# A change to a kernel

A Trainium2 kernel in raw Bass. Each change is traced through the code before it is run; then its result is given, and at the end why.

## The inputs

The reference program's inputs, by name, type and shape:

~~~text
x: float32 [8, 128, 128]
ctx_2048: float32 [8, 128, 256]
itok_Bx1_68_817: int32 [8, 1]
L0_attn_ln_gamma: float32 [128]
L0_attn_ln_beta: float32 [128]
L0_attn_Wq: float32 [128, 1024]
L0_attn_Wk: float32 [128, 1024]
L0_attn_Wv: float32 [128, 1024]
L0_attn_Wo: float32 [1024, 128]
L0_xattn_b: float32 [128]
L0_ffn_router_w: float32 [8, 128]
L0_ffn_gate_w: float32 [8, 256, 128]
L0_ffn_up_w: float32 [8, 256, 128]
L0_ffn_down_w: float32 [8, 128, 256]
~~~

## The kernel

This version passes the check below. Parts that the changes do not touch are left out, as marked.

~~~python
from contextlib import ExitStack
import concourse.bass as bass
from concourse import mybir
F32 = mybir.dt.float32
F32R = mybir.dt.float32r
BF16 = mybir.dt.bfloat16
F16 = mybir.dt.float16
I32 = mybir.dt.int32
ALU = mybir.AluOpType
ACT = mybir.ActivationFunctionType
AX_X = mybir.AxisListType.X
SIZE = {F32: 4, F32R: 4, BF16: 2, F16: 2, I32: 4}
P = 128
B = 8
D = 128
H = 16
DH = 64
HU = 4
UB = H // HU
NU = B * UB
GB = 2
NG = B // GB
TG = H // 2
NT = NG * TG
XH = D // H
PARTS = 3
KROWS = PARTS * PARTS * XH
KMAX = KROWS + 2 * PARTS
KALL = KMAX + PARTS
VC = PARTS * XH + 1
EPS = 1e-5
E = 8
FI = 256
NTOK = B * P
NF = NG * E
PT_LAG, PV_LAG = 2, 3
TAIL = UB - 1 + PV_LAG
XLEAD = 2 * UB
XS = NU - XLEAD
ST_LAG = XLEAD
PX_LAG = ST_LAG + 2
XTAIL = UB - 1 + PX_LAG
X2T = XTAIL + 4
ROUTE = XTAIL + 6
SX_ALT = XLEAD + 2 * (TAIL - UB + 1)
EL_DVE = 16
W0 = NU - UB
F0 = NU + UB * 2
STEPS = F0 + NF + 3
assert UB * (GB - 1) + X2T + 1 < XLEAD + 2 * (F0 - NU)
def x_items(n):
    if n < XS:
        return ()
    return (n - XS,) if n < NU else (XLEAD + 2 * (n - NU), XLEAD + 2 * (n - NU) + 1)
def mask_parts():
    import numpy as np
    rest, out = np.float32(-1e12), []
    for _ in range(PARTS):
        top = np.array([rest], np.float32).view(np.uint32) & np.uint32(0xFFFF0000)
        out.append(float(top.view(np.float32)[0]))
        rest = np.float32(rest - np.float32(out[-1]))
    assert rest == 0
    return out
def decoder_layer(nc, x_in, ctx_in, seq_len, gamma, beta, wq, wk, wv, wo, key_bias, router_w, gate_w, up_w,
                  down_w, out):
    stack = ExitStack()
    with stack:
        sem = lambda name: stack.enter_context(nc.semaphore(name))
        KB = 1024
        base = (nc.sbuf_base + 63) // 64 * 64
        ARENA = 207 * KB
        stack.enter_context(nc.sbuf_tensor("arena", [P, ARENA // 4 + 16], F32))
        def at(name, kb, shape, dt=F32):
            n = SIZE[dt]
            for size in shape[1:]:
                n *= size
            assert kb * KB + n <= ARENA, name
            return nc.alloc_sbuf_tensor_at(name, shape, dt, offset=base + int(kb * KB))
        def shelf(kb, end):
            cur = [kb * KB]
            def put(name, shape, dt=F32):
                n = SIZE[dt]
                for size in shape[1:]:
                    n *= size
                t = nc.alloc_sbuf_tensor_at(name, shape, dt, offset=base + cur[0])
                cur[0] += (n + 31) // 32 * 32
                assert cur[0] <= end * KB, name
                return t
            return put
        X = at("X", 0, [P, B, D])
# ... lines 91 to 94 left out
        CV = at("CV", 16, [P, B, D])
        QP = at("QP", 20, [P, H, NTOK], BF16)
        KP = at("KP", 52, [P, H, NTOK], BF16)
# ... lines 98 to 103 left out
        VP = at("VP", 180, [P, 3, HU * D])
        EX = at("EX", 186, [P, 3, HU * P])
        PTs = at("PTs", 192, [P, 3, HU * P])
        WK = at("WK", 132, [P, H * DH])
        WQ = at("WQ", 136, [P, H * DH])
        WV = at("WV", 140, [P, H * DH])
        WKT = at("WKT", 144, [P, 8, D])
        WVT = at("WVT", 164, [P, 8, D])
        WQBD = at("WQBD", 168, [P, 8, 2, D])
        WOBD = at("WOBD", 186, [P, 8, 2, D])
        XHAT = at("XHAT", 20, [P, B, D])
        XTF = at("XTF", 24, [D, NTOK])
        put = shelf(52, 84)
        CK = put("CK", [P, B, D])
        CKT = put("CKT", [P, B, D])
        KR = put("KR", [D, P])
        KT = put("KT", [D, 2, PARTS, P], BF16)
        BROW = put("BROW", [1, P])
        BRES = put("BRES", [1, P])
        BPT = put("BPT", [1, PARTS, P], BF16)
        SLI = put("SLI", [B, 1], I32)
        SLF = put("SLF", [B, 1])
        KIX = put("KIX", [B, P])
        MPT = put("MPT", [B, PARTS, P], BF16)
        put = shelf(116, 132)
        XV = put("XV", [P, B, H, VC], BF16)
        E32 = put("E32", [P, 2, HU * P])
        PXS = put("PXS", [P, 2, H, VC])
        NMX2 = put("NMX2", [P, 2, H])
        MXT = put("MXT", [H, 2, PARTS, P], BF16)
        MR = put("MR", [H, P])
        WTE = put("WTE", [P, GB, E])
        EH = at("EH", 172, [P, 4, HU * P], F16)
        EL = at("EL", 176, [P, 4, HU * P], F16)
        WH = [at("WGh", 148, [D, E, FI], F32R), at("WUh", 132, [D, E, FI], F32R)]
        WL = [at("WGl", 156, [D, E, FI], F32R), at("WUl", 140, [D, E, FI], F32R)]
        WD = at("WD", 164, [P, E, 2, D])
        GRAW = at("GRAW", 84, [P, 2 * E, D])
        URAW = at("URAW", 92, [P, 2 * E, D])
        DRAW = at("DRAW", 100, [P, E, 2, P])
        X2Th = at("X2Th", 84, [D, NG, GB * P], F32R)
        X2Tl = at("X2Tl", 88, [D, NG, GB * P], F32R)
        SG = at("SG", 92, [P, 2, 2, GB * P])
        HT = at("HT", 96, [P, 2, 2, GB * P])
        Z = at("Z", 100, [P, B, D])
        OUT = at("OUT", 104, [P, B, D])
        put = shelf(108, 116)
        LG, PR, EQ, HOT1, HOT2, WT = (put(n, [P, NG, GB, E]) for n in ("LG", "PR", "EQ", "HOT1", "HOT2", "WT"))
        ROWS = put("ROWS", [P, 8, GB])
        NUM = put("NUM", [P, D])
        XR = put("XR", [P, H])
        put = shelf(198, 207)
        ID = put("ID", [P, P])
        ONES = put("ONES", [P, P], BF16)
        Y = put("Y", [P, 2, D])
        QT = put("QT", [P, 2, PARTS, P], BF16)
        QR = put("QR", [D, P])
        QTN = put("QTN", [P, D])
        GBC = put("GBC", [P, 2])
        HALF = put("HALF", [P, B])
        NMX = put("NMX", [P, 4, HU])
        SUM = put("SUM", [P, 4, HU])
        RCP = put("RCP", [P, 4, HU])
        BST = put("BST", [P, B, 6])
        BMV = put("BMV", [P, B, 2])
        VE = put("VE", [P, B])
        RS = put("RS", [P, B])
        TST = put("TST", [P, 6])
        TMV = put("TMV", [P, 2, 2])
        TVE = put("TVE", [P, 2])
        TRS = put("TRS", [P, 2])
        RW = put("RW", [D, E])
        RWh = put("RWh", [D, E], F32R)
        RWl = put("RWl", [D, E], F32R)
        bank = [stack.enter_context(nc.psum_tensor(f"bank{i}", [P, 512], F32)) for i in range(8)]
        T_BANK, V_BANK, S_BANK, PT_BANK, ACC = 0, 1, (2, 3), 4, 6
        G_BANK, U_BANK, ST_BANK, PX_BANK, SX_BANK, Y_BANK = 0, 1, (2, 3), 4, 5, 6
        sx_bank = lambda x: bank[Y_BANK] if SX_ALT <= x < SX_ALT + 12 and x % 2 else bank[SX_BANK]
        TURNED = bank[7][:, 0:P]
        MX_T = bank[7][0:H, P:2 * P]
        ROUTER = bank[7][:, 2 * P:2 * P + GB * E]
        dram = lambda name, shape, dt: nc.dram_tensor(name, shape, dt, kind="Internal").ap()
        k_rows = dram("k_rows", [PARTS, PARTS, XH * H, NTOK], BF16)
        q_rows = dram("q_rows", [B, PARTS, PARTS, XH * H, P], BF16)
        m_rows = dram("m_rows", [B, PARTS * H, P], BF16)
# ... lines 189 to 203 left out
        m_out = [sem(f"m_out{b}") for b in range(B)]
        m_in = [sem(f"m_in{b}") for b in range(B)]
# ... lines 206 to 210 left out
        def due(n, first, every, count):
            i, off = divmod(n - first, every)
            return i if off == 0 and 0 <= i < count else None
        k_step = lambda b: 2 * b + 3
        q_step = lambda b: UB * b + TAIL + 2
        by_dve = lambda m: m < EL_DVE and m % 2 == 1
        def el_done(m):
            mine = by_dve(m)
            return s["el_dve" if mine else "el_pool"], sum(by_dve(i) == mine for i in range(m + 1))
        @block.sync
        def _(sp):
# ... lines 222 to 235 left out
            def keys_out(b):
                sp.wait_ge(s["kt_done"], b + 1)
                for i in range(PARTS):
                    sp.dma_start(k_rows[i].rearrange("j r k -> r j k")[:, :, b * P:(b + 1) * P],
                                 KT[:, b % 2, :, :]).then_inc(k_out[b % 2], 16)
            def queries(b):
                sp.wait_ge(s["qt_done"], b + 1)
                for j in range(PARTS):
                    sp.dma_start(q_rows[b].rearrange("i j r q -> j r i q")[j], QT[:, b % 2, :, :]).then_inc(q_out[b], 16)
                sp.wait_ge(q_out[b], 16 * PARTS)
                sp.dma_start(QP[0:KROWS, :, b * P:(b + 1) * P],
                             q_rows[b].rearrange("i j (d h) q -> (i j d) h q", h=H)).then_inc(q_in[b], 16)
            def keys_in():
                for i in range(2):
                    sp.wait_ge(k_out[i], 16 * PARTS * B // 2)
                sp.wait_ge(s["rows_out"], 32)
                sp.dma_start(KP[0:KROWS, :, :],
                             k_rows.rearrange("i j (d h) k -> (i j d) h k", h=H)).then_inc(s["kp_in"], 16)
                sp.dma_start(KP[KROWS:KROWS + PARTS, :, :].rearrange("r h (b k) -> r (h b) k", k=P),
                             bias_rows[:, None, :].broadcast_to([PARTS, H * B, P])).then_inc(s["kp_in"], 16)
                for b in range(B):
                    sp.dma_start(KP[KROWS + PARTS:KMAX, :, b * P:(b + 1) * P],
                                 mask_rows[b, :, None, :].broadcast_to([PARTS, H, P])).then_inc(s["kp_in"], 16)
                sp.dma_start(KP[KMAX:KALL, :, :].rearrange("r h (b k) -> r (h b) k", k=P),
                             ONES[0:PARTS, None, :].broadcast_to([PARTS, H * B, P])).then_inc(s["kp_in"], 16)
            sp.wait_ge(s["ones_ready"], 1)
            sp.wait_ge(s["xtl_done"], 2)
            sp.dma_start(QP[KROWS:KMAX, :, :].rearrange("r h (b q) -> r (h b) q", q=P),
                         ONES[0:KMAX - KROWS, None, :].broadcast_to([KMAX - KROWS, H * B, P])).then_inc(s["one_rows"], 16)
            for n in range(STEPS):
                if (b := due(n, k_step(0), 2, B)) is not None:
                    keys_out(b)
                    if b == B - 1:
                        keys_in()
                if (b := due(n, q_step(0), UB, B)) is not None:
                    queries(b)
                if n == TG * (NG - 1):
                    sp.wait_ge(s["t_full"], NT)
                    sp.dma_start(GRAW[:, :, :], gate_w.rearrange("e (c p) h -> p (e c) h", p=P)).then_inc(s["gate_in"], 16)
                    sp.dma_start(URAW[:, :, :], up_w.rearrange("e (c p) h -> p (e c) h", p=P)).then_inc(s["up_in"], 16)
                if n == NU + 2:
                    sp.wait_ge(s["v_full"], NU)
                    sp.dma_start(DRAW[:, :, :, :], down_w.rearrange("e h (c i) -> h e c i", c=2)).then_inc(s["down_in"], 16)
                for x in x_items(n):
                    if (b := due(x, UB, UB, B)) is not None:
                        sp.wait_ge(s["mt_done"], b + 1)
                        sp.dma_start(m_rows[b].rearrange("(p h) q -> h p q", h=H), MXT[:, b % 2, :, :]).then_inc(m_out[b], 16)
                        sp.wait_ge(m_out[b], 16)
                        sp.dma_start(QP[KMAX:KALL, :, b * P:(b + 1) * P],
                                     m_rows[b].rearrange("(p h) q -> p h q", h=H)).then_inc(m_in[b], 16)
                if (grp := due(n, F0 + E + 1, E, NG)) is not None:
                    for b in range(GB * grp, GB * grp + GB):
                        sp.wait_ge(s["out_ready"], b + 1)
                        sp.dma_start(out[b], OUT[:, b, :]).then_inc(s["stored"], 16)
            sp.wait_ge(s["stored"], 16 * B)
        @block.gpsimd
        def _(pool):
            g = nc.gpsimd
            chain = [0]
            def link(ins):
                chain[0] += 1
                ins.then_inc(s["pool_link"], 1)
                pool.wait_ge(s["pool_link"], chain[0])
# ... lines 299 to 319 left out
            def deviation(i):
                pool.wait_ge(s["var_ready"], i + 1)
                g.tensor_tensor(TRS[:, i % 2:i % 2 + 1], TVE[:, i % 2:i % 2 + 1], HALF[:, 0:1],
                                ALU.pow).then_inc(s["rstd_ready"], 1)
            for n in range(STEPS):
                if (b := due(n, TAIL, UB, B)) is not None:
                    deviation(b)
                if n < NU:
                    pool.wait_ge(s["sum_recip"], n + 1)
                    e = EX[:, n % 3, :].rearrange("q (h k) -> q h k", h=HU)
# ... lines 330 to 334 left out
                if n == XS:
                    pool.wait_ge(s["s_full"], TG * (NG - 1))
                    g.memset(XV[:, :, :, VC - 1:VC].rearrange("k b h c -> k (b h) c"), 1.0)
                    g.iota(WTE[:, :, :], pattern=[[0, GB], [-1, E]], base=E, channel_multiplier=0,
                           allow_small_or_imprecise_dtypes=True).then_inc(s["consts"], 1)
                for x in x_items(n):
                    if (b := due(x, UB, UB, B)) is not None:
                        pool.wait_ge(s["mxr_done"], b + 1)
                        link(g.tensor_copy(MXT[:, b % 2, 1, :], MR[:, :]))
                        g.tensor_tensor(MXT[:, b % 2, 2, :], MR[:, :], MXT[:, b % 2, 1, :], ALU.subtract).then_inc(s["mt_done"], 1)
                    m = x - ST_LAG
                    if 0 <= m < NU and not by_dve(m):
# ... lines 347 to 351 left out
                    if (b := due(x, XTAIL, UB, B)) is not None:
# ... lines 353 to 358 left out
                        link(g.tensor_tensor(num, num, part(0), ALU.add))
                    if (b := due(x, XTAIL + 1, UB, B)) is not None:
                        num = NUM[:, :].rearrange("q (h d) -> q h d", h=H)
                        pool.wait_ge(s["num_done"], b + 1)
# ... lines 363 to 366 left out
                        g.tensor_tensor(Y[:, b % 2, :], NUM[:, :], X1[:, b, :], ALU.add).then_inc(s["sums_added"], 1)
                    if (b := due(x, XTAIL + 2, UB, B)) is not None:
                        deviation(B + b)
                if (grp := due(n, F0 + E + 1, E, NG)) is not None:
                    pool.wait_ge(s["last_var"], grp + 1)
                    gb = slice(GB * grp, GB * grp + GB)
                    g.tensor_tensor(RS[:, gb], VE[:, gb], HALF[:, gb], ALU.pow).then_inc(s["last_rstd"], 1)
        @block.scalar
        def _(act):
# ... lines 376 to 380 left out
            def setup(i, out_ap, then):
                act.wait_ge(s["setup_full"], i + 1)
                a.activation(out_ap, sbank(i)[:, :], ACT.Copy).then_inc(then, 1)
            def t_high(t):
                grp, pair = divmod(t, TG)
                act.wait_ge(s["t_full"], t + 1)
                b_ = bank[t % 2] if t < TG else bank[T_BANK]
                a.activation(Th[:, grp % 2, :, 2 * pair:2 * pair + 2, :].rearrange("d b h k -> d h b k"),
                             b_[:, :].rearrange("d (h b k) -> d h b k", h=2, b=GB), ACT.Copy).then_inc(s["th_done"], 1)
            for i in range(2):
                setup(K0 + i, WKT[:, 4 * i:4 * i + 4, :], set_done[K0 + i])
            for i in range(2):
                act.wait_ge(s["xtf_done"], i + 1)
                a.activation(XTh[:, 512 * i:512 * i + 512], XTF[:, 512 * i:512 * i + 512], ACT.Copy).then_inc(s["xth_done"], 1)
            for i in range(4):
                setup(M0 + i, Mh[:, 4 * i:4 * i + 4, :], s["mh_done"])
            for i in range(2):
                setup(WV0 + i, WVT[:, 4 * i:4 * i + 4, :], set_done[WV0 + i])
            for i in range(4):
                t_high(2 * i)
                t_high(2 * i + 1)
                setup(O0 + i, Vh[:, 4 * i:4 * i + 4, :], s["oh_done"])
            values = lambda p: XV[:, :, :, p * XH:(p + 1) * XH].rearrange("k b h d -> k (b h) d")
            raw_values = CV[:, :, :].rearrange("k b (h d) -> k (b h) d", h=H)
            for n in range(STEPS):
                if n in (XS + 1, XS + 3):
                    part = (n - XS) // 2
                    if part:
                        act.wait_ge(s["v0_left"], 1)
                    else:
                        act.wait_ge(s["cv_in"], 16)
                        act.wait_ge(s["s_full"], TG * (NG - 1))
                    a.activation(values(part), raw_values, ACT.Copy).then_inc(s["value_part"], 1)
                if n + TG < NT:
                    t_high(n + TG)
                if n < NU:
                    act.wait_ge(s["max_done"], n + 1)
                    if n >= 3:
                        act.wait_ge(s["pt_full"], n - 2)
                    for j in range(HU):
                        ins = a.activation(EX[:, n % 3, j * P:(j + 1) * P], bank[S_BANK[n % 2]][:, j * P:(j + 1) * P],
                                           ACT.Exp, bias=NMX[:, n % 4, j:j + 1], accum_out=SUM[:, n % 4, j:j + 1])
                    ins.then_inc(s["exp_done"], 1)
                k = n - PT_LAG
                if 0 <= k < NU:
                    act.wait_ge(s["v_full"], k + 1)
                    if k >= 3:
                        act.wait_ge(s["pv_full"], k - 2)
                    a.activation(VP[:, k % 3, :], bank[V_BANK][:, :], ACT.Copy).then_inc(s["v_done"], 1)
                if (b := due(n, k_step(0), 2, B)) is not None:
                    act.wait_ge(s["kt_full"], b + 1)
                    if b >= 2:
                        act.wait_ge(k_out[b % 2], 16 * PARTS * (b // 2))
                    a.activation(KT[:, b % 2, 0, :], TURNED, ACT.Copy).then_inc(s["kh_done"], 1)
                if (b := due(n, q_step(0), UB, B)) is not None:
                    act.wait_ge(s["qt_full"], b + 1)
                    if b >= 2:
                        act.wait_ge(q_out[b - 2], 16 * PARTS)
                    a.activation(QT[:, b % 2, 0, :], TURNED, ACT.Copy, scale=float(XH) ** -0.5).then_inc(s["qh_done"], 1)
                f = n - F0
                if 0 <= f < NF:
                    act.wait_ge(s["g_full"], f + 1)
                    if f >= 2:
                        act.wait_ge(s["hu_done"], f - 1)
                    a.activation(SG[:, f % 2, :, :].rearrange("i c t -> i (c t)"), bank[G_BANK][:, :],
                                 ACT.Tanh, scale=0.5).then_inc(s["tanh_done"], 1)
                for x in x_items(n):
                    if (b := due(x, UB, UB, B)) is not None:
                        act.wait_ge(s["mt_full"], b + 1)
                        if b >= 2:
                            act.wait_ge(m_out[b - 2], 16)
                        a.activation(MXT[:, b % 2, 0, :], MX_T, ACT.Copy).then_inc(s["mxh_done"], 1)
                    if (b := due(x, XTAIL, UB, B)) is not None:
                        act.wait_ge(s["px_full"], UB * b + UB)
                        if b >= 2:
                            act.wait_ge(s["sums_added"], b - 1)
                            act.wait_ge(s["num_done"], b - 1)
                        a.activation(PXS[:, b % 2, :, :].rearrange("q h c -> q (h c)"), bank[PX_BANK][:, 0:H * VC],
                                     ACT.Copy).then_inc(s["px_read"], 1)
                    m = x - ST_LAG
                    if 0 <= m < NU:
                        act.wait_ge(s["st_full"], m + 1)
                        if m >= 4:
# ... lines 464 to 466 left out
                        if m == 0:
                            act.wait_ge(s["s_full"], NU)
                        a.activation(EH[:, m % 4, :], bank[ST_BANK[m % 2]][:, :], ACT.Exp).then_inc(s["eh_done"], 1)
                        a.activation(E32[:, m % 2, :], bank[ST_BANK[m % 2]][:, :], ACT.Exp).then_inc(s["e32_done"], 1)
                    if (b := due(x, X2T, UB, B)) is not None:
                        act.wait_ge(s["x2t_full"], b + 1)
                        grp, half = divmod(b, GB)
                        if b == 0:
                            act.wait_ge(s["w_full"], UB)
                        a.activation(X2Th[:, grp, half * P:(half + 1) * P], TURNED, ACT.Copy).then_inc(s["x2h_done"], 1)
                    if (grp := due(x, UB * (GB - 1) + ROUTE, UB * GB, NG)) is not None:
                        act.wait_ge(s["router_read"], grp + 1)
                        a.activation(PR[:, grp, :, :], LG[:, grp, :, :], ACT.Exp).then_inc(s["route_exp"], 1)
                    if x == x_items(n)[0] and (w := due(n, W0, 1, 3 * UB)) is not None:
                        act.wait_ge(s["w_full"], w + 1)
                        es = slice(2 * (w % 4), 2 * (w % 4) + 2)
                        if w < 8:
                            a.activation(WH[w // 4][:, es, :], bank[T_BANK][:, :].rearrange("h (e i) -> h e i", e=2),
                                         ACT.Copy).then_inc(s["wh_done"], 1)
                        else:
                            a.activation(WD[:, es, :, :], bank[T_BANK][:, :].rearrange("i (e c h) -> i e c h", e=2, c=2),
                                         ACT.Copy, scale=0.5).then_inc(s["w_done"], 1)
        @block.vector
        def _(dve):
            v = nc.vector
            chain = [0]
            def mark(ins):
                chain[0] += 1
                ins.then_inc(s["dve_link"], 1)
            def link(ins):
                mark(ins)
                dve.wait_ge(s["dve_link"], chain[0])
# ... lines 499 to 528 left out
            def low_weights(i, item, high, low_):
                hs = slice(4 * i, 4 * i + 4)
                v.tensor_tensor(low_[:, hs, :], sbank(item)[:, :].rearrange("p (h d) -> p h d", h=4),
                                high[:, hs, :].bitcast(F32), ALU.subtract).then_inc(set_done[item], 1)
            def t_low(t):
                grp, pair = divmod(t, TG)
                dve.wait_ge(s["th_done"], t + 1)
                b_ = bank[t % 2] if t < TG else bank[T_BANK]
                to = lambda T: T[:, grp % 2, :, 2 * pair:2 * pair + 2, :].rearrange("d b h k -> d h b k")
                v.tensor_tensor(to(Tl), b_[:, :].rearrange("d (h b k) -> d h b k", h=2, b=GB), to(Th).bitcast(F32),
                                ALU.subtract).then_inc(s["tl_done"], 1)
# ... lines 540 to 548 left out
            v.tensor_copy(RWh[:, :], RW[:, :]).then_inc(s["rw_split"], 1)
            dve.wait_ge(s["rw_split"], 1)
            v.tensor_tensor(RWl[:, :], RW[:, :], RWh[:, :].bitcast(F32), ALU.subtract).then_inc(s["rw_split"], 1)
# ... lines 552 to 554 left out
            def statistics(i, y):
                link(v.bn_stats(TST[:, :], y))
                link(v.bn_aggr(TMV[:, i % 2, :], TST[:, :]))
                v.tensor_scalar(TVE[:, i % 2:i % 2 + 1], TMV[:, i % 2, 1:2], EPS, None, ALU.add).then_inc(s["var_ready"], 1)
            def normalise(i, to, y):
                dve.wait_ge(s["rstd_ready"], i + 1)
                return v.tensor_scalar(to, y, TMV[:, i % 2, 0:1], TRS[:, i % 2:i % 2 + 1], ALU.subtract, ALU.mult)
            def route(grp, part):
                q = grp
                row = lambda i: ROWS[:, i, :]
                wide = lambda i: ROWS[:, i, :, None].broadcast_to([P, GB, E])
                pr, eq, lg = PR[:, q, :, :], EQ[:, q, :, :], LG[:, q, :, :]
                hots = HOT1[:, q, :, :], HOT2[:, q, :, :]
                dve.wait_ge(s["dve_link"], chain[0])
                if part == 0:
                    dve.wait_ge(s["router_full"], GB * (grp + 1))
                    router = ROUTER.rearrange("t (b e) -> t b e", b=GB)
                    link(v.tensor_reduce(row(0), router, axis=AX_X, op=ALU.max))
                    v.tensor_tensor(lg, router, wide(0), ALU.subtract).then_inc(s["router_read"], 1)
                elif part == 1:
                    dve.wait_ge(s["route_exp"], grp + 1)
                    link(v.tensor_reduce(row(1), pr, axis=AX_X, op=ALU.add))
                    link(v.reciprocal(row(2), row(1)))
                    mark(v.tensor_tensor(pr, pr, wide(2), ALU.mult))
                elif part in (2, 3):
                    k = part - 2
                    src = lg if k else pr
                    dve.wait_ge(s["consts"], 1)
                    link(v.tensor_reduce(row(3 + k), src, axis=AX_X, op=ALU.max))
                    link(v.tensor_tensor(eq, src, wide(3 + k), ALU.is_equal))
                    link(v.tensor_tensor(eq, eq, WTE[:, :, :], ALU.mult))
                    link(v.tensor_reduce(row(5), eq, axis=AX_X, op=ALU.max))
                    if k == 0:
                        link(v.tensor_tensor(hots[0], eq, wide(5), ALU.is_equal))
                        mark(v.scalar_tensor_tensor(lg, hots[0], -2.0, pr, ALU.mult, ALU.add))
                    else:
                        mark(v.tensor_tensor(hots[1], eq, wide(5), ALU.is_equal))
                else:
                    mark(v.tensor_tensor(row(6), row(3), row(4), ALU.add))
                    link(v.tensor_tensor(eq, hots[0], hots[1], ALU.add))
                    mark(v.reciprocal(row(7), row(6)))
                    link(v.tensor_tensor(eq, eq, pr, ALU.mult))
                    v.tensor_tensor(WT[:, q, :, :], eq, wide(7), ALU.mult).then_inc(s["weights_ready"], 1)
            def scores_max(x):
                b, u = unit(x)
                if u == 0 and b >= 2:
                    dve.wait_ge(s["mt_full"], b - 1)
                dve.wait_ge(s["sx_full"], x + 1)
                v.tensor_reduce(NMX2[:, b % 2, HU * u:HU * u + HU],
                                sx_bank(x)[:, :].rearrange("q (h k) -> q h k", h=HU),
                                axis=AX_X, op=ALU.max, negate=True).then_inc(s["maxx_done"], 1)
            def x_item(x):
                m = x - ST_LAG - 1
                if 0 <= m < NU and by_dve(m):
                    dve.wait_ge(s["e32_done"], m + 1)
                    if m >= 4:
                        dve.wait_ge(s["px_full"], m - 3)
                    v.tensor_tensor(EL[:, m % 4, :], E32[:, m % 2, :], EH[:, m % 4, :],
                                    ALU.subtract).then_inc(s["el_dve"], 1)
                if 0 <= x < NU:
                    scores_max(x)
                if (b := due(x, UB, UB, B)) is not None:
                    dve.wait_ge(s["mxh_done"], b + 1)
                    if b:
                        dve.wait_ge(s["mt_done"], b)
                    v.tensor_tensor(MR[:, :], MX_T, MXT[:, b % 2, 0, :], ALU.subtract).then_inc(s["mxr_done"], 1)
                if (b := due(x, XTAIL + 1, UB, B)) is not None:
                    dve.wait_ge(s["px_read"], b + 1)
                    if b:
                        dve.wait_ge(s["sums_added"], b)
                    v.reciprocal(XR[:, :], PXS[:, b % 2, :, VC - 1]).then_inc(s["num_done"], 1)
                if (b := due(x, XTAIL + 2, UB, B)) is not None:
                    dve.wait_ge(s["sums_added"], b + 1)
                    statistics(B + b, Y[:, b % 2, :])
                if (b := due(x, XTAIL + 3, UB, B)) is not None:
                    normalise(B + b, X2[:, b, :], Y[:, b % 2, :]).then_inc(s["x2_normed"], 1)
                if (b := due(x, X2T + 1, UB, B)) is not None:
                    grp, half = divmod(b, GB)
                    dve.wait_ge(s["x2h_done"], b + 1)
                    c = slice(half * P, (half + 1) * P)
                    v.tensor_tensor(X2Tl[:, grp, c], TURNED, X2Th[:, grp, c].bitcast(F32),
                                    ALU.subtract).then_inc(s["x2l_done"], 1)
                for part in range(5):
                    if (grp := due(x, UB * (GB - 1) + ROUTE + part, UB * GB, NG)) is not None:
                        route(grp, part)
            for n in range(STEPS):
                if n < NU:
                    dve.wait_ge(s["s_full"], n + 1)
                    v.tensor_reduce(NMX[:, n % 4, :], bank[S_BANK[n % 2]][:, :].rearrange("q (h k) -> q h k", h=HU),
                                    axis=AX_X, op=ALU.max, negate=True).then_inc(s["max_done"], 1)
                if n + TG < NT:
                    t_low(n + TG)
                k = n - PT_LAG
                if 0 <= k < NU:
                    dve.wait_ge(s["pt_full"], k + 1)
                    if k >= 3:
                        dve.wait_ge(s["pv_full"], k - 2)
                    v.tensor_copy(PTs[:, k % 3, :], bank[PT_BANK][:, :]).then_inc(s["pt_done"], 1)
                if (b := due(n, TAIL + 1, UB, B)) is not None:
                    normalise(b, X1[:, b, :], Y[:, b % 2, :])
# ... lines 655 to 658 left out
                if (b := due(n, TAIL, UB, B)) is not None:
# ... lines 660 to 662 left out
                    statistics(b, Y[:, b % 2, :])
                if (b := due(n, q_step(0), UB, B)) is not None:
                    dve.wait_ge(s["qh_done"], b + 1)
                    v.scalar_tensor_tensor(QR[:, :], TURNED, float(XH) ** -0.5, QT[:, b % 2, 0, :], ALU.mult,
                                           ALU.subtract).then_inc(s["q_read"], 1)
                    dve.wait_ge(s["q_read"], b + 1)
                    link(v.tensor_copy(QT[:, b % 2, 1, :], QR[:, :]))
                    v.tensor_tensor(QT[:, b % 2, 2, :], QR[:, :], QT[:, b % 2, 1, :], ALU.subtract).then_inc(s["qt_done"], 1)
                if (b := due(n, k_step(0), 2, B)) is not None:
# ... lines 672 to 674 left out
                    v.tensor_tensor(KR[:, :], TURNED, KT[:, b % 2, 0, :], ALU.subtract).then_inc(s["kr_done"], 1)
                if n in (XS + 1, XS + 3):
                    part = (n - XS) // 2
                    dve.wait_ge(s["value_part"], part + 1)
                    values = lambda p: XV[:, :, :, p * XH:(p + 1) * XH].rearrange("k b h d -> k (b h) d")
                    raw_values = CV[:, :, :].rearrange("k b (h d) -> k (b h) d", h=H)
                    v.tensor_tensor(values(2) if part else raw_values, raw_values, values(part),
                                    ALU.subtract).then_inc(s["vparts_ready" if part else "v0_left"], 1)
                if n < NU:
                    dve.wait_ge(s["exp_done"], n + 1)
                    v.reciprocal(RCP[:, n % 4, :], SUM[:, n % 4, :]).then_inc(s["sum_recip"], 1)
                items = x_items(n)
                f = n - F0
                if 0 <= f < NF:
                    dve.wait_ge(s["tanh_done"], f + 1)
                    gated = SG[:, f % 2, :, :].rearrange("i c t -> i (c t)")
                    v.scalar_tensor_tensor(gated, gated, 1.0, bank[G_BANK][:, :], ALU.add, ALU.mult).then_inc(s["gated"], 1)
                if items:
                    x_item(items[0])
                if (w := due(n, W0, 1, 2 * UB)) is not None:
                    dve.wait_ge(s["wh_done"], w + 1)
                    es = slice(2 * (w % 4), 2 * (w % 4) + 2)
                    v.tensor_tensor(WL[w // 4][:, es, :], bank[T_BANK][:, :].rearrange("h (e i) -> h e i", e=2),
                                    WH[w // 4][:, es, :].bitcast(F32), ALU.subtract).then_inc(s["w_done"], 1)
                if 0 <= f < NF:
                    dve.wait_ge(s["gated"], f + 1)
                    dve.wait_ge(s["u_full"], f + 1)
                    if f >= 2:
                        dve.wait_ge(s["dn_full"], f - 1)
                    v.tensor_tensor(HT[:, f % 2, :, :].rearrange("i c t -> i (c t)"), bank[U_BANK][:, :], gated,
                                    ALU.mult).then_inc(s["hu_done"], 1)
                if items[1:]:
                    x_item(items[1])
                f = n - F0 - 1
                if 0 <= f < NF:
# ... lines 710 to 720 left out
                    ins.then_inc(s["y_acc"], 1)
                if (grp := due(n, F0 + E, E, NG)) is not None:
                    dve.wait_ge(s["y_acc"], E * (grp + 1))
                    bs = range(GB * grp, GB * grp + GB)
# ... lines 725 to 730 left out
                    v.tensor_scalar(VE[:, bs[0]:bs[0] + GB], BMV[:, bs[0]:bs[0] + GB, 1], EPS, None,
                                    ALU.add).then_inc(s["last_var"], 1)
                if (grp := due(n, F0 + E + 1, E, NG)) is not None:
                    dve.wait_ge(s["last_rstd"], grp + 1)
                    for b in range(GB * grp, GB * grp + GB):
# ... lines 736 to 738 left out
        def _(pe):
            mm = nc.tensor.matmul
            turn = nc.tensor.transpose
            def split_mm(out_ap, ah, al, bh, bl):
                mm(out_ap, ah, bh, start=True, stop=False)
                mm(out_ap, ah, bl, start=False, stop=False)
                return mm(out_ap, al, bh, start=False, stop=True)
            pe.wait_ge(s["ident"], 1)
            def room(i):
                if i >= 4:
                    j = i - 4
                    if X0 <= j < X0 + 2:
                        pe.wait_ge(s["xtf_done"], j - X0 + 1)
                    else:
                        pe.wait_ge(set_done[j], 1)
            def transposes(i, src):
                room(i)
                for j in range(4):
                    ins = turn(sbank(i)[:, j * P:(j + 1) * P], src(j), ID[:, :])
                ins.then_inc(s["setup_full"], 1)
            def weight_product(i0, i, wt, bd):
                room(i0 + i)
                for j in range(2):
                    c = 2 * i + j
                    ins = mm(sbank(i0 + i)[:, 2 * D * j:2 * D * (j + 1)], wt[:, c, :],
                             bd[:, c, :, :].rearrange("p j d -> p (j d)"), start=True, stop=True)
                ins.then_inc(s["setup_full"], 1)
            def t_product(t):
                grp, pair = divmod(t, TG)
                pe.wait_ge(s["xtl_done"], grp // 2 + 1)
                if t < TG:
                    b_ = bank[t % 2]
                    pe.wait_ge(set_done[M0 + pair // 2], 1)
                    if t >= 2:
                        pe.wait_ge(s["tl_done"], t - 1)
                else:
                    b_ = bank[T_BANK]
                    pe.wait_ge(s["tl_done"], t)
                c = slice(grp * GB * P, (grp + 1) * GB * P)
                for j in range(2):
                    h = 2 * pair + j
                    ins = split_mm(b_[:, GB * P * j:GB * P * (j + 1)], Mh[:, h, :], Ml[:, h, :], XTh[:, c], XTl[:, c])
                ins.then_inc(s["t_full"], 1)
            def x_item(n, x):
                if (b := due(x, UB, UB, B)) is not None:
                    pe.wait_ge(s["maxx_done"], UB * (b + 1))
                    if b:
                        pe.wait_ge(s["mxr_done"], b)
                    pe.wait_ge(s["q_read"], sum(q_step(i) <= n for i in range(B)))
                    x2_before = sum(UB * i + X2T < x for i in range(B))
                    if x2_before:
                        pe.wait_ge(s["x2l_done"], x2_before)
                        if x2_before // GB:
                            pe.wait_ge(s["router_read"], x2_before // GB)
                    turn(MX_T, NMX2[:, b % 2, :], ID[:, :]).then_inc(s["mt_full"], 1)
                if 0 <= x < NU:
                    b, u = unit(x)
                    c = slice(b * P, (b + 1) * P)
                    if x == 0:
                        pe.wait_ge(s["kp_in"], 16 * (3 + B))
                        pe.wait_ge(s["one_rows"], 16)
                        pe.wait_ge(set_done[15], 1)
                    elif SX_ALT < x <= SX_ALT + 12:
# ... lines 802 to 807 left out
                    for j in range(HU):
                        h = HU * u + j
                        ins = mm(sx_bank(x)[:, j * P:(j + 1) * P], QP[0:KMAX, h, c], KP[0:KMAX, h, c], start=True, stop=True)
                    ins.then_inc(s["sx_full"], 1)
                m = x - ST_LAG
                if 0 <= m < NU:
                    b, u = unit(m)
                    c = slice(b * P, (b + 1) * P)
                    if m < 2:
                        pe.wait_ge(s["exp_done"], NU - 1 + m)
                    else:
                        pe.wait_ge(s["e32_done"], m - 1)
                    pe.wait_ge(m_in[b], 16)
                    for j in range(HU):
                        h = HU * u + j
                        ins = mm(bank[ST_BANK[m % 2]][:, j * P:(j + 1) * P], KP[0:KALL, h, c], QP[0:KALL, h, c], start=True, stop=True)
                    ins.then_inc(s["st_full"], 1)
                m = x - PX_LAG
                if 0 <= m < NU:
                    b, u = unit(m)
                    pe.wait_ge(*el_done(m))
                    if u == 0:
# ... lines 830 to 834 left out
                        else:
                            pe.wait_ge(s["pt_done"], NU)
                    for j in range(HU):
                        h = HU * u + j
# ... lines 839 to 841 left out
                    ins.then_inc(s["px_full"], 1)
                if (b := due(x, X2T, UB, B)) is not None:
                    pe.wait_ge(s["x2_normed"], b + 1)
                    pe.wait_ge(s["mxr_done"], sum(UB * (i + 1) <= x for i in range(B)))
                    if b:
                        pe.wait_ge(s["x2l_done"], b)
                        if b // GB:
                            pe.wait_ge(s["router_read"], b // GB)
                    else:
                        pe.wait_ge(s["q_read"], B)
                    turn(TURNED, X2[:, b, :], ID[:, :]).then_inc(s["x2t_full"], 1)
                if (b := due(x, X2T + 2, UB, B)) is not None:
                    grp, half = divmod(b, GB)
                    pe.wait_ge(s["x2l_done"], b + 1)
                    pe.wait_ge(s["rw_split"], 2)
                    if grp:
                        pe.wait_ge(s["router_read"], grp)
                    c = slice(half * P, (half + 1) * P)
                    split_mm(ROUTER[:, half * E:(half + 1) * E], X2Th[:, grp, c], X2Tl[:, grp, c],
                             RWh[:, :], RWl[:, :]).then_inc(s["router_full"], 1)
            def expert_in(f, gu):
                grp, e = divmod(f, E)
                if e == 0:
                    pe.wait_ge(s["x2l_done"], GB * (grp + 1))
                if f == 0:
                    pe.wait_ge(s["w_done"], 3 * UB)
                    pe.wait_ge(s["v_done"], NU)
                else:
                    pe.wait_ge(s["hu_done" if gu else "gated"], f)
                for i in range(2):
                    ic = slice(i * P, (i + 1) * P)
                    ins = split_mm(bank[(G_BANK, U_BANK)[gu]][:, i * GB * P:(i + 1) * GB * P], WH[gu][:, e, ic],
                                   WL[gu][:, e, ic], X2Th[:, grp, :], X2Tl[:, grp, :])
                ins.then_inc(s["u_full" if gu else "g_full"], 1)
# ... lines 876 to 899 left out
            for n in range(STEPS):
                if n < NU:
                    b, u = unit(n)
                    c = slice(b * P, (b + 1) * P)
                    grp = b // GB
                    if n < 2:
                        pe.wait_ge(set_done[12 + n], 1)
                    else:
                        pe.wait_ge(s["exp_done"], n - 1)
                    pe.wait_ge(s["tl_done"], TG * grp + 2 * u + 2)
                    t_of = lambda T: T[:, grp % 2, b % GB, HU * u:HU * u + HU, :].rearrange("d h k -> d (h k)")
                    split_mm(bank[S_BANK[n % 2]][:, :], XTh[:, c], XTl[:, c], t_of(Th), t_of(Tl)).then_inc(s["s_full"], 1)
                if n + TG < NT:
                    t_product(n + TG)
                k = n - PT_LAG
                if 0 <= k < NU:
                    b, u = unit(k)
                    c = slice(b * P, (b + 1) * P)
                    if k == 0:
                        pe.wait_ge(s["tl_done"], TG)
                    else:
                        pe.wait_ge(s["v_done"], k)
# ... lines 922 to 932 left out
                k = n - PV_LAG
                if 0 <= k < NU:
                    b, u = unit(k)
                    pe.wait_ge(s["pt_done"], k + 1)
                    pe.wait_ge(s["v_done"], k + 1)
                    if u == 0 and b:
                        pe.wait_ge(s["y_added"], b)
                    for j in range(HU):
                        ins = mm(bank[ACC][:, 0:D], PTs[:, k % 3, j * P:(j + 1) * P], VP[:, k % 3, j * D:(j + 1) * D],
                                 start=u == 0 and j == 0, stop=u == UB - 1 and j == HU - 1)
                    ins.then_inc(s["pv_full"], 1)
                if (b := due(n, k_step(0), 2, B)) is not None:
                    if b:
                        pe.wait_ge(s["kr_done"], b)
                    else:
                        pe.wait_ge(s["ck_turned"], 1)
                    q_before = sum(q_step(i) < n for i in range(B))
                    if q_before:
                        pe.wait_ge(s["q_read"], q_before)
                    turn(TURNED, CKT[:, b, :], ID[:, :]).then_inc(s["kt_full"], 1)
                if (b := due(n, q_step(0), UB, B)) is not None:
                    pe.wait_ge(s["x_normed"], b + 1)
                    pe.wait_ge(s["kr_done"], sum(k_step(i) <= n for i in range(B)))
                    if b:
                        pe.wait_ge(s["q_read"], b)
                    mx_before = sum(UB * (i + 1) < (x_items(n) or (0,))[0] for i in range(B))
                    if mx_before:
                        pe.wait_ge(s["mxr_done"], mx_before)
                    turn(TURNED, QTN[:, :], ID[:, :]).then_inc(s["qt_full"], 1)
                items = x_items(n)
                f = n - F0
                if 0 <= f < NF:
                    expert_in(f, 0)
                if items:
                    x_item(n, items[0])
                if (w := due(n, W0, 1, 3 * UB)) is not None:
                    if w == 0:
                        pe.wait_ge(s["tl_done"], NT)
                    else:
                        pe.wait_ge(s["w_done"], w)
                    pe.wait_ge(s[("gate_in", "up_in", "down_in")[w // 4]], 16)
                    for j in range(4):
                        if w < 8:
# ... lines 976 to 980 left out
                if 0 <= f < NF:
                    expert_in(f, 1)
                if items[1:]:
                    x_item(n, items[1])
                f = n - F0 - 1
                if 0 <= f < NF:
# ... lines 987 to 998 left out
_INS = ["x", "ctx_2048", "itok_Bx1_68_817", "L0_attn_ln_gamma", "L0_attn_ln_beta", "L0_attn_Wq", "L0_attn_Wk",
        "L0_attn_Wv", "L0_attn_Wo", "L0_xattn_b", "L0_ffn_router_w", "L0_ffn_gate_w", "L0_ffn_up_w", "L0_ffn_down_w"]
def kernel(**inputs):
# ... lines 1002 to 1006 left out
    for name in _INS:
        a = np.ascontiguousarray(inputs[name])
        arrays[f"in_{name}"] = a
        args.append(nc.dram_tensor(f"in_{name}", a.shape, mybir.dt.from_np(a.dtype), kind="ExternalInput").ap())
    args.append(nc.dram_tensor("out_0", (B, P, D), F32, kind="ExternalOutput").ap())
# ... lines 1012 to 1015 left out
~~~

## The check

Each version is built for the chip and then run in the instruction-level simulator with its race detector on. The run must end, and the outputs must be finite and agree with the reference within bounds. A version can fail by a data race, a semaphore race, a deadlock, NaN or inf, wrong values, a read of memory that it has not written, or a refusal by the build. The simulator fills memory that was never written with NaN and refuses most reads of bytes that still belong to an earlier tile.

## Change 1, to the kernel above

~~~diff
--- before.py
+++ after.py
@@ -40,8 +40,8 @@
 ST_LAG = XLEAD
 PX_LAG = ST_LAG + 2
 XTAIL = UB - 1 + PX_LAG
-X2T = XTAIL + 4
-ROUTE = XTAIL + 6
+X2T = XTAIL + 5
+ROUTE = XTAIL + 8
 SX_ALT = XLEAD + 2 * (TAIL - UB + 1)
 EL_DVE = 16
 W0 = NU - UB
@@ -279,10 +279,8 @@
                 for x in x_items(n):
                     if (b := due(x, UB, UB, B)) is not None:
                         sp.wait_ge(s["mt_done"], b + 1)
-                        sp.dma_start(m_rows[b].rearrange("(p h) q -> h p q", h=H), MXT[:, b % 2, :, :]).then_inc(m_out[b], 16)
-                        sp.wait_ge(m_out[b], 16)
-                        sp.dma_start(QP[KMAX:KALL, :, b * P:(b + 1) * P],
-                                     m_rows[b].rearrange("(p h) q -> p h q", h=H)).then_inc(m_in[b], 16)
+                        for p in range(PARTS):
+                            sp.dma_start(QP[KMAX + p:KMAX + p + 1, :, b * P:(b + 1) * P], MXT[0:H, b % 2, p, :]).then_inc(m_in[b], 16)
                 if (grp := due(n, F0 + E + 1, E, NG)) is not None:
                     for b in range(GB * grp, GB * grp + GB):
                         sp.wait_ge(s["out_ready"], b + 1)
@@ -400,6 +398,12 @@
                 t_high(2 * i)
                 t_high(2 * i + 1)
                 setup(O0 + i, Vh[:, 4 * i:4 * i + 4, :], s["oh_done"])
+            def maxima_high(x):
+                if (b := due(x, UB, UB, B)) is not None:
+                    act.wait_ge(s["mt_full"], b + 1)
+                    if b >= 2:
+                        act.wait_ge(m_in[b - 2], 16 * PARTS)
+                    a.activation(MXT[:, b % 2, 0, :], MX_T, ACT.Copy).then_inc(s["mxh_done"], 1)
             values = lambda p: XV[:, :, :, p * XH:(p + 1) * XH].rearrange("k b h d -> k (b h) d")
             raw_values = CV[:, :, :].rearrange("k b (h d) -> k (b h) d", h=H)
             for n in range(STEPS):
@@ -413,6 +417,8 @@
                     a.activation(values(part), raw_values, ACT.Copy).then_inc(s["value_part"], 1)
                 if n + TG < NT:
                     t_high(n + TG)
+                if XS <= n < NU:
+                    maxima_high(n - XS)
                 if n < NU:
                     act.wait_ge(s["max_done"], n + 1)
                     if n >= 3:
@@ -445,11 +451,8 @@
                     a.activation(SG[:, f % 2, :, :].rearrange("i c t -> i (c t)"), bank[G_BANK][:, :],
                                  ACT.Tanh, scale=0.5).then_inc(s["tanh_done"], 1)
                 for x in x_items(n):
-                    if (b := due(x, UB, UB, B)) is not None:
-                        act.wait_ge(s["mt_full"], b + 1)
-                        if b >= 2:
-                            act.wait_ge(m_out[b - 2], 16)
-                        a.activation(MXT[:, b % 2, 0, :], MX_T, ACT.Copy).then_inc(s["mxh_done"], 1)
+                    if n >= NU:
+                        maxima_high(x)
                     if (b := due(x, XTAIL, UB, B)) is not None:
                         act.wait_ge(s["px_full"], UB * b + UB)
                         if b >= 2:
@@ -635,13 +638,16 @@
                     v.tensor_tensor(X2Tl[:, grp, c], TURNED, X2Th[:, grp, c].bitcast(F32),
                                     ALU.subtract).then_inc(s["x2l_done"], 1)
                 for part in range(5):
-                    if (grp := due(x, UB * (GB - 1) + ROUTE + part, UB * GB, NG)) is not None:
+                    if (grp := due(x, UB * (GB - 1) + ROUTE + (part + 1) // 2, UB * GB, NG)) is not None:
                         route(grp, part)
             for n in range(STEPS):
                 if n < NU:
                     dve.wait_ge(s["s_full"], n + 1)
                     v.tensor_reduce(NMX[:, n % 4, :], bank[S_BANK[n % 2]][:, :].rearrange("q (h k) -> q h k", h=HU),
                                     axis=AX_X, op=ALU.max, negate=True).then_inc(s["max_done"], 1)
+                items = x_items(n)
+                if items and n < NU:
+                    x_item(items[0])
                 if n + TG < NT:
                     t_low(n + TG)
                 k = n - PT_LAG
@@ -683,13 +689,12 @@
                 if n < NU:
                     dve.wait_ge(s["exp_done"], n + 1)
                     v.reciprocal(RCP[:, n % 4, :], SUM[:, n % 4, :]).then_inc(s["sum_recip"], 1)
-                items = x_items(n)
                 f = n - F0
                 if 0 <= f < NF:
                     dve.wait_ge(s["tanh_done"], f + 1)
                     gated = SG[:, f % 2, :, :].rearrange("i c t -> i (c t)")
                     v.scalar_tensor_tensor(gated, gated, 1.0, bank[G_BANK][:, :], ALU.add, ALU.mult).then_inc(s["gated"], 1)
-                if items:
+                if items and n >= NU:
                     x_item(items[0])
                 if (w := due(n, W0, 1, 2 * UB)) is not None:
                     dve.wait_ge(s["wh_done"], w + 1)
@@ -784,7 +789,7 @@
                     pe.wait_ge(s["maxx_done"], UB * (b + 1))
                     if b:
                         pe.wait_ge(s["mxr_done"], b)
-                    pe.wait_ge(s["q_read"], sum(q_step(i) <= n for i in range(B)))
+                    pe.wait_ge(s["q_read"], sum(q_step(i) < n + (n >= NU) for i in range(B)))
                     x2_before = sum(UB * i + X2T < x for i in range(B))
                     if x2_before:
                         pe.wait_ge(s["x2l_done"], x2_before)
@@ -817,7 +822,7 @@
                         pe.wait_ge(s["exp_done"], NU - 1 + m)
                     else:
                         pe.wait_ge(s["e32_done"], m - 1)
-                    pe.wait_ge(m_in[b], 16)
+                    pe.wait_ge(m_in[b], 16 * PARTS)
                     for j in range(HU):
                         h = HU * u + j
                         ins = mm(bank[ST_BANK[m % 2]][:, j * P:(j + 1) * P], KP[0:KALL, h, c], QP[0:KALL, h, c], start=True, stop=True)
@@ -850,7 +855,7 @@
                     else:
                         pe.wait_ge(s["q_read"], B)
                     turn(TURNED, X2[:, b, :], ID[:, :]).then_inc(s["x2t_full"], 1)
-                if (b := due(x, X2T + 2, UB, B)) is not None:
+                if (b := due(x, X2T + 3, UB, B)) is not None:
                     grp, half = divmod(b, GB)
                     pe.wait_ge(s["x2l_done"], b + 1)
                     pe.wait_ge(s["rw_split"], 2)
@@ -909,6 +914,9 @@
                     pe.wait_ge(s["tl_done"], TG * grp + 2 * u + 2)
                     t_of = lambda T: T[:, grp % 2, b % GB, HU * u:HU * u + HU, :].rearrange("d h k -> d (h k)")
                     split_mm(bank[S_BANK[n % 2]][:, :], XTh[:, c], XTl[:, c], t_of(Th), t_of(Tl)).then_inc(s["s_full"], 1)
+                items = x_items(n)
+                if items and n < NU:
+                    x_item(n, items[0])
                 if n + TG < NT:
                     t_product(n + TG)
                 k = n - PT_LAG
@@ -955,15 +963,14 @@
                     pe.wait_ge(s["kr_done"], sum(k_step(i) <= n for i in range(B)))
                     if b:
                         pe.wait_ge(s["q_read"], b)
-                    mx_before = sum(UB * (i + 1) < (x_items(n) or (0,))[0] for i in range(B))
+                    mx_before = sum(UB * (i + 1) < (x_items(n) or (0,))[0] + (n < NU) for i in range(B))
                     if mx_before:
                         pe.wait_ge(s["mxr_done"], mx_before)
                     turn(TURNED, QTN[:, :], ID[:, :]).then_inc(s["qt_full"], 1)
-                items = x_items(n)
                 f = n - F0
                 if 0 <= f < NF:
                     expert_in(f, 0)
-                if items:
+                if items and n >= NU:
                     x_item(n, items[0])
                 if (w := due(n, W0, 1, 3 * UB)) is not None:
                     if w == 0:
~~~

### Trace

**Step 1. Hunks in order.**
1. `X2T` becomes XTAIL + 5 and `ROUTE` becomes XTAIL + 8. All users of these offsets shift, bank 7 users included.
2. SP: the bounce through `m_rows` becomes three direct DMAs from MXT to QP per b, on `m_in[b]`; `m_out` is no longer used.
3. ACT: new `maxima_high`, with wait `m_in[b - 2]` at 48; called early for XS <= n < NU, at the old place for n >= NU.
4. DVE: `route` parts are packed by `(part + 1) // 2`; `x_item` moves up for n < NU.
5. PE: the `q_read` count in the MX_T turn changes; the `m_in` wait becomes 48; the router product goes from X2T + 2 to X2T + 3; `x_item` moves up for n < NU; `mx_before` changes.

**Step 2. Constants.** UB = 4, NU = 32, XLEAD = 8, XS = 24, PX_LAG = 10, XTAIL = 13. X2T goes 17 to 18, ROUTE goes 19 to 21. F0 = 40. The assert gives 4 + 18 + 1 = 23 < 8 + 16 = 24, so it holds. For n = 24..31 the item is x = n - 24; n = 32 carries 8 and 9, n = 38 carries 20 and 21, n = 40 carries 24 and 25.

**Step 3. Do the direct DMAs carry the same data?** Before, MXT[h, p, q] went to row p*16 + h and then to QP[KMAX + p, h, q]. Now `QP[KMAX + p:KMAX + p + 1, :, ...]` takes `MXT[0:H, b % 2, p, :]`: 1 x 16 x 128 elements from 16 x 128, in the same order. The ranks differ, but the element counts agree; the Trainium skill does not say whether the ranks must match. The destination is one partition (78, 79 or 80) with steps inside its row, so the partition comes from dim 0 only. Three increments of 16 go to `m_in[b]` and PE waits for 48, the full sum. The DMA page of the Trainium skill warns of intermediate values when several DMAs share a semaphore; nothing waits on one here.

**Step 4. May MXT be overwritten too early?** ACT waits `m_in[b - 2]` at `16 * PARTS` before writing part 0. DVE follows through `mxh_done`, and Pool writes parts 1 and 2 after `mxr_done`. All three writes come after the old reads. The removed `m_out` wait is thus replaced by the line `act.wait_ge(m_in[b - 2], 16 * PARTS)`.

**Step 5. Does the early x_item hang at n = 28 (x = 4)?** PE issues the S product, then `turn(MX_T, ...)`. It needs `maxx_done` 4 (DVE, n = 27) and `q_read` with q_step(i) = 4i + 8 < 28, which is 5; the fifth is DVE's at n = 24. ACT at n = 28 starts with `maxima_high(4)`, waiting for `mt_full` 1. DVE then does scores_max(4), waits `mxh_done` 1 and increments `mxr_done`. The query turn of n = 28 follows on PE with mx_before: 4 < 4 + 1, so 1. It waits for exactly that increment. No cycle. At n = 32, x = 8, the order is the old one and the count is q_step < 33, which is 7.

**Step 6. Are other parts of x_item for x = 0..7 disturbed?** m = x - 8 is negative throughout, so only scores and maxima run. `kp_in` comes from SP at n = 17. Lines 802 to 807 are left out; what they wait for cannot be stated.

**Step 7. Packing of route.** Offsets for parts 0..4 are 0, 1, 1, 2, 2. Parts 1 and 2 then run in one DVE item, each opened by `dve.wait_ge(s["dve_link"], chain[0])`, which covers the preceding `mark`. This closes.

**Step 8. Does the shift of the router product respect bank 7?** Its users on PE are: the MX_T turn at x = 4, 8, ..., 32; the TURNED turn at x = 18 + 4b; the router product at x = 21 + 4b. Formerly these were at 17 + 4b and 19 + 4b, so an MX_T turn never fell between an X2 turn and its router product. Now x = 20 falls between 18 and 21.

The product at x = 21 waits for `x2l_done` 1 (DVE, x = 19) and `rw_split` 2. It does not wait for `mxr_done` 5, the reading of MX_T from x = 20. Do other PE waits order it? At x = 21, m = 13 waits `e32_done` 12, which is ACT's at x = 19, before `maxima_high(20)`. The PX part, m = 11, waits `el_dve` for 11, which DVE issues in x_item(20) before its MR subtraction. So on the printed lines ROUTER may be written while ACT or DVE reads MX_T in the same bank, quadrant 0. The columns differ, but the PSUM page of the Trainium skill states that disjoint columns of a bank still collide. This is a possible conflict, subject to the timing and to the hidden lines.

**Step 9. Are the waits on `router_read` still satisfiable?** The MX_T turn computes
`x2_before = sum(UB * i + X2T < x for i in range(B))`
and then
`pe.wait_ge(s["router_read"], x2_before // GB)`.
At x = 20: 18 < 20 gives 1, and 1 // 2 = 0, no wait. At x = 24 (b = 5): 18 and 22 are below 24, so x2_before = 2 and PE waits for `router_read` >= 1.

Who increments it? Only `route(grp, 0)` on DVE. For grp 0 it runs at x = 4 * 1 + 21 + 0 = 25, after `dve.wait_ge(s["router_full"], GB * (grp + 1))`, which is 2. `router_full` rises once per b at `due(x, X2T + 3, UB, B)`: b = 0 at x = 21, b = 1 at x = 25.

So PE at x = 24 needs an increment that depends on PE's own product at x = 25, later in its program (n = 40, second item). In the old numbering the products were at 19 and 23 and `route` part 0 was at 23, all ahead of 24. The X2 turn at 26 would have been fine; the MX_T turn at 24 is not.

**Step 10. Can anything else release it?** PE's stream is one program: `x_item(n, items[0])` with x = 24 precedes `x_item(n, items[1])` with x = 25. DVE stops too, since scores_max(24) needs `sx_full` 25 behind the same PE wait. No other printed line increments `router_read` or `router_full`. The cycle does not depend on timing.

**Step 11. Weighing.** The direct copy, the early maxima and the route packing hold up on the printed lines. Two faults come from delaying the router product by two positions: an unordered use of bank 7 at x = 21, earlier but dependent on overlap or on how it is flagged, and a wait at x = 24 that can never be met. The second is certain on every schedule and ranks first. The forecast is that the run stops with PE waiting for `router_read` 1 at n = 40; a report of the bank 7 conflict is the main alternative.

Verdict before the run: it deadlocks (chance of passing: 3 in 100).

### Result

The version failed with a data race.

~~~text
PsumBankConflict: PSUM bank conflict (core 0): PE WRITE(bank7) and the earlier Activation READ(bank7) both use PSUM bank 7, partitions 0-31, and nothing orders them: the earlier instruction is Activation instruction #270 and engine PE is only synchronized with Activation instructions through #269.
Prior Instruction I-1199 : ACT Activation wait:S[m_in2]>=48 out=[dt.bfloat16@MXT_90_set:[[768, 16], [1, 128]]] in=[dt.float32@bank7_set+128:[[512, 16], [1, 128]], 0, 1, 0] func=ActivationFunctionType.Copy  update:S[mxh_done]++1
Current Instruction I-4284 :  PE Matmult wait:S[rw_split]>=2 out=[dt.float32@bank7_set+256:[[512, 128], [1, 8]]] in=[dt.float32r@RWh_138_set:[[8, 128], [1, 8]], dt.float32r@X2Th_103_set:[[1024, 128], [1, 128]]] start_tensor_calc=True stop_tensor_calc=False tile_size=(128, 128) tile_position=(0, 0) 
~~~

## Trying a fix

Step 8 found this: `S[m_in2]>=48` marks `maxima_high(20)`, Activation #270, and I-4284 is the router product of x = 21, writing bank 7 at +256 with PE synchronized only through #269. Step 9's unattainable `router_read` count lies behind it and is mended too.

~~~diff
--- before.py
+++ after.py
@@ -794,6 +794,7 @@
                     if x2_before:
                         pe.wait_ge(s["x2l_done"], x2_before)
-                        if x2_before // GB:
-                            pe.wait_ge(s["router_read"], x2_before // GB)
+                        routed = sum(UB * (GB * i + GB - 1) + ROUTE < x for i in range(NG))
+                        if routed:
+                            pe.wait_ge(s["router_read"], routed)
                     turn(MX_T, NMX2[:, b % 2, :], ID[:, :]).then_inc(s["mt_full"], 1)
                 if 0 <= x < NU:
@@ -860,4 +861,5 @@
                     pe.wait_ge(s["x2l_done"], b + 1)
                     pe.wait_ge(s["rw_split"], 2)
+                    pe.wait_ge(s["mxr_done"], sum(UB * (i + 1) <= x for i in range(B)))
                     if grp:
                         pe.wait_ge(s["router_read"], grp)
~~~

At x = 21 the product waits for `mxr_done` 5, which follows both reads of MX_T and comes from x = 20, so no cycle arises. The turns at 24, 28 and 32 now ask for `router_read` 0, 1 and 1; the reads fall at x = 25 and 33. The route of group 0 still ends at x = 27, before its first expert result. The left-out bank 6 waits and later buffer reuse remain the risk, a modest one. Chance of passing: 87 in 100.

The patched version passed the check.

The pass confirms both mends together: each router product is ordered after the readings of MX_T before it, and the MX_T turn at x = 24 no longer asks for `router_read`. It does not test either hunk alone, nor a chip, where the patched version was not run. This cures the fault and adds no order beyond need. Direct copies, early maxima and route packing stay.

## Why change 1 failed

What protected the products before the change was their place. They stood at x = 19 and 23, and the TURNED turns at 17 and 21 waited for `mxr_done` 4 and 5, so every MX_T reading was ordered before the product behind it. With `X2T + 3` an MX_T turn falls between the two.

Rule, from the Trainium skill's PSUM page: accesses by two engines to one bank and quadrant must be ordered, disjoint columns included. A chip could raise `PSUM_COLLISION` and return wrong reads if the two overlap; not run.

For the hang of step 9, which no run reached, the rule is that no increment a wait asks for may depend, directly or through other engines, on an instruction that stands behind that wait in the waiting engine's own program.

The trace in hindsight. Step 8 found this pair with the right numbers, but called it "a possible conflict, subject to the timing". Step 11 then ranked the hang first as "certain on every schedule". The message reports "nothing orders them", which is judged from the waits, and the product at x = 21 (n = 38) precedes the wait at x = 24 (n = 40). Step 11 itself called the pair "earlier"; with step 8's waits that should have reversed the ranking. The hidden waits left some doubt.

The hang of steps 9 and 10 recounts correctly. The patched version does not have it: `routed` counts the groups whose `route` part 0 lies before x, which gives 0 at x = 24 and 1 at x = 28, after the product and route at x = 25.

To carry over. When a matmul into a shared PSUM bank is moved later in a schedule, list which other users of that bank it now falls behind and check that it waits for their readers. An unordered pair found this way should be ranked by where it is reached, ahead of a certain hang that comes later.
